# A change to a kernel

A Trainium2 kernel in raw Bass. Each change is traced through the code before it is run; then its result is given, and at the end why.

## The inputs

From the reference program:

~~~python
kernel_name = 'mk_xattn_ffn_d4_seqx_r4_0bbb23'
~~~

The reference program's inputs, by name, type and shape:

~~~text
x: float32 [4, 512, 256]
ctx_768: float32 [4, 64, 192]
L0_xattn_w_q: float32 [256, 1024]
L0_xattn_w_k: float32 [192, 1024]
L0_xattn_w_v: float32 [192, 1024]
L0_xattn_w_out: float32 [1024, 256]
L0_xattn_b_out: float32 [256]
L0_ffn_W1: float32 [256, 1024]
L0_ffn_b1: float32 [1024]
L0_ffn_A1: float32 [3, 256, 8]
L0_ffn_B1: float32 [3, 8, 1024]
L0_ffn_R1: float32 [256, 3]
L0_ffn_W2: float32 [1024, 256]
L0_ffn_b2: float32 [256]
L0_ffn_A2: float32 [3, 1024, 8]
L0_ffn_B2: float32 [3, 8, 256]
L0_ffn_R2: float32 [1024, 3]
L1_xattn_Wq: float32 [256, 256]
L1_xattn_bq: float32 [256]
L1_xattn_Wk: float32 [256, 192]
L1_xattn_bk: float32 [256]
L1_xattn_Wv: float32 [256, 192]
L1_xattn_bv: float32 [256]
L1_xattn_Wo: float32 [256, 256]
L1_xattn_bo: float32 [256]
L1_ffn_w1: float32 [1024, 256]
L1_ffn_conv_w: float32 [1024, 1, 3]
L1_ffn_conv_b: float32 [1024]
L1_ffn_w2: float32 [256, 1024]
L2_xattn_Wq: float32 [256, 256]
L2_xattn_bq: float32 [256]
L2_xattn_Wk: float32 [192, 256]
L2_xattn_bk: float32 [256]
L2_xattn_Wv: float32 [192, 256]
L2_xattn_bv: float32 [256]
L2_xattn_W1: float32 [256, 512]
L2_xattn_b1: float32 [512]
L2_xattn_W2: float32 [512, 256]
L2_xattn_b2: float32 [256]
L2_ffn_Wqkv: float32 [6, 256, 3072]
L2_ffn_q_scale: float32 [6, 64]
L2_ffn_k_scale: float32 [6, 64]
L2_ffn_Wo: float32 [6, 1024, 256]
L2_ffn_ln_g: float32 [6, 256]
L2_ffn_ln_b: float32 [6, 256]
L2_ffn_W1: float32 [6, 256, 1364]
L2_ffn_b1: float32 [6, 1364]
L2_ffn_W2: float32 [6, 682, 256]
L2_ffn_b2: float32 [6, 256]
L3_xattn_Wq: float32 [256, 256]
L3_xattn_bq: float32 [256]
L3_xattn_Wk: float32 [192, 256]
L3_xattn_bk: float32 [256]
L3_xattn_Wv: float32 [192, 256]
L3_xattn_bv: float32 [256]
L3_xattn_Wo: float32 [256, 256]
L3_xattn_bo: float32 [256]
L3_xattn_scale: float32 [1]
L3_ffn_routing_W: float32 [8, 256]
L3_ffn_expert_bias: float32 [8]
L3_ffn_sW1: float32 [256, 128]
L3_ffn_sb1: float32 [128]
L3_ffn_sW2: float32 [128, 256]
L3_ffn_sb2: float32 [256]
L3_ffn_rW1: float32 [8, 256, 128]
L3_ffn_rb1: float32 [8, 128]
L3_ffn_rW2: float32 [8, 128, 256]
L3_ffn_rb2: float32 [8, 256]
~~~

## The kernel

This version passes the check below. Parts that the changes do not touch are left out, as marked.

~~~python
from contextlib import ExitStack
import concourse.bass as bass
from concourse import mybir
F32 = mybir.dt.float32
BF16 = mybir.dt.bfloat16
F32R = mybir.dt.float32r
ALU = mybir.AluOpType
ACT = mybir.ActivationFunctionType
AX = mybir.AxisListType
P = 128
B = 4
T = 512
NT = T // P
D = 256
KD = D // P
# ... lines 16 to 25 left out
    pe.matmul(out, weights[0].bitcast(F32R), moving[0].bitcast(F32R), start=start, stop=False)
    pe.matmul(out, upper(weights[0]), moving[1], start=False, stop=False)
    return pe.matmul(out, weights[1], upper(moving[0]), start=False, stop=stop)
class Signal:
    def __init__(self, sem, per, ahead=0):
        self.sem, self.per, self.ahead = sem, per, ahead
    def at(self, it, k=0):
# ... lines 33 to 45 left out
class Section:
# ... lines 47 to 51 left out
    def sig(self, name, per=1, ahead=0):
        sem = self.ctx.enter_context(self.nc.semaphore(f"{self.name}_{name}"))
        self.numbers.append(sem.num)
        return Signal(sem, per, ahead)
# ... lines 56 to 61 left out
class LayerNorm:
    def __init__(self, s, K, ps, squares=None, banks=(0, 1)):
        self.K, self.ps = K, ps
# ... lines 65 to 85 left out
    def dve_center(self, dve, it, x_all_of):
        dve.wait_ge(self.mean_ready.sem, self.mean_ready.at(it, 1))
        mean = self.ps[:, self.mean_bank:self.mean_bank + 1, :].broadcast_to([P, KD, T])
        dve.tensor_tensor(self.xc[:, :, :], x_all_of, mean, ALU.subtract).then_inc(self.centered_ready.sem, 1)
    def dve_scale(self, dve, it):
        dve.wait_ge(self.rstd_ready.sem, self.rstd_ready.at(it, 1))
        rstd = self.rstd[:, :].rearrange("p (a t) -> p a t", a=1).broadcast_to([P, KD, T])
        dve.tensor_tensor(self.xn[:, :, :], self.xc[:, :, :], rstd, ALU.mult).then_inc(self.xn_ready.sem, 1)
# ... lines 94 to 96 left out
    def act_rstd(self, act, it):
# ... lines 98 to 100 left out
        act.activation(self.rstd[:, :], self.rstd[:, :], ACT.Exp, scale=-0.5).then_inc(self.rstd_ready.sem, 1)
def cross_attention(nc, K, name, H, hd, w, scale=1.0, scale_in=None, ffn=None):
# ... lines 103 to 108 left out
    VB = -(-A // BANK)
    VW = min(BANK, A)
# ... lines 111 to 116 left out
    Y_BANKS = (4, 5)
    V_BANKS = (5, 0)
    with ExitStack() as ctx:
        s = Section(nc, ctx, name)
        ps = ctx.enter_context(nc.psum_tensor(f"{name}_ps", [P, 8, BANK], F32))
# ... lines 122 to 149 left out
        wk_loaded, wv_loaded, wq_loaded, loaded = s.sig("wk_loaded"), s.sig("wv_loaded"), s.sig("wq_loaded"), s.sig("weights_loaded")
        vec_loaded = s.sig("vectors_loaded")
# ... lines 152 to 214 left out
        for b in range(B):
            lead.append(("val_in", b))
        lead += [("scale", 0)] + [("query", 0, c) for c in range(NC)] + [("mean", 1)]
        lead += [("chunk", 0, n) for n in range(NT * CH)]
        lead += [("var", 1), ("exact", 0, 0), ("maxturn", 0), ("scale", 1)]
        order = lead
# ... lines 221 to 223 left out
        def _(sp):
            def load(dst, src):
                n_loads[0] += 16
                sp.dma_start(dst, src).then_inc(loaded.sem, 16)
            def load_vector(dst, src):
                n_vectors[0] += 16
                sp.dma_start(dst, src).then_inc(vec_loaded.sem, 16)
# ... lines 231 to 256 left out
            sp.wait_ge(vec_loaded.sem, n_vectors[0])
            sp.wait_ge(loaded.sem, n_loads[0])
        @block.tensor
        def _(pe):
            def mean(b):
# ... lines 262 to 328 left out
            def maxturn(b):
# ... lines 330 to 353 left out
            def out(b, c):
                if b == 0 and c == 0:
                    pe.wait_ge(loaded.sem, n_loads[0])
                pe.wait_ge(ot_taken.sem, ot_taken.at(b, c + 1))
                for m in range(KD):
                    ins = pe.matmul(ps[:, Y_BANKS[m], :], wo[:, c, m * P:(m + 1) * P], oT[:, c, :],
# ... lines 360 to 362 left out
            def up(b, f):
                if b == 0 and f == 0:
                    pe.wait_ge(loaded.sem, n_loads[0])
# ... lines 366 to 373 left out
            def down(b, f):
                pe.wait_ge(h_taken.sem, h_taken.at(b, f + 1))
                for m in range(KD):
                    ins = pe.matmul(ps[:, Y_BANKS[m], :], w2[:, f, m * P:(m + 1) * P], hid[:, f, :],
# ... lines 378 to 380 left out
            for what, b, *at in order:
                if what == "mean":
                    mean(b)
                elif what == "var":
# ... lines 385 to 397 left out
                elif what == "maxturn":
                    maxturn(b)
# ... lines 400 to 405 left out
                elif what == "up":
                    up(b, *at)
                elif what == "down":
                    down(b, *at)
        @block.vector
        def _(dve):
# ... lines 412 to 418 left out
            def key(n):
                dve.wait_ge(k_ready.sem, n + 1)
                if n == 0:
                    dve.wait_ge(vec_loaded.sem, n_vectors[0])
                for i in range(KC):
                    c = n * KC + i
                    keys = ps[:, 2 + n % 2, i * B * KEYS:(i + 1) * B * KEYS].rearrange("p (b n) -> p b n", b=B)
                    for j in range(nh):
                        if biased:
                            ins = dve.tensor_scalar(kblk[:, :, c, j, :], keys, bk[:, c:c + 1], K.rows(hd, j), ALU.add, ALU.mult)
                        else:
                            ins = dve.tensor_scalar(kblk[:, :, c, j, :], keys, K.rows(hd, j), None, ALU.mult)
                ins.then_inc(k_taken.sem, 1)
            def query(b, c):
                dve.wait_ge(q_ready.sem, q_ready.at(b, c + 1))
                if scale_in is not None:
                    dve.tensor_scalar(qT[:, b % 2, c, :], ps[:, 2 + c % 2, :], bq[:, c:c + 1], qscale[:, 0:1],
                                      ALU.add, ALU.mult).then_inc(q_taken.sem, 1)
                else:
                    dve.tensor_scalar(qT[:, b % 2, c, :], ps[:, 2 + c % 2, :], bq[:, c:c + 1], None,
                                      ALU.add).then_inc(q_taken.sem, 1)
            def chunk(b, n):
                dve.wait_ge(s_ready.sem, s_ready.at(b, n + 1))
                at = n % CH * (BANK // KEYS)
                dve.tensor_reduce(mtok[:, n // CH, at:at + BANK // KEYS], ps[:, n % 2, :].rearrange("p (h n) -> p h n", n=KEYS),
                                  AX.X, ALU.max).then_inc(s_max.sem, 1)
            def value(b, j):
# ... lines 446 to 449 left out
                for a, part in enumerate(parts):
                    ins = dve.reciprocal(rec[:, j % 2, a * tiles:(a + 1) * tiles, :], part[:, :, :, hd])
                ins.then_inc(rec_ready.sem, 1)
                dve.wait_ge(rec_ready.sem, rec_ready.at(b, j + 1))
                for a, part in enumerate(parts):
# ... lines 455 to 457 left out
                    ins = dve.tensor_tensor(to, part[:, :, :, 0:hd], r.broadcast_to([P, tiles, 2, hd]), ALU.mult)
                ins.then_inc(o_norm.sem, 1)
            def update(b):
                dve.wait_ge(y_ready.sem, y_ready.at(b, 1))
                for m in range(KD):
                    xm = K.x[:, m, b, 1:T + 1]
                    ins = dve.scalar_tensor_tensor(out=xm, in0=ps[:, Y_BANKS[m], :], scalar=bo[:, m:m + 1], in1=xm,
                                                   op0=ALU.add, op1=ALU.add)
                ins.then_inc(x_done.sem, 1)
            for what, b, *at in order:
                if what == "mean":
                    ln.dve_center(dve, b, K.x[:, :, b, 1:T + 1])
                elif what == "scale":
# ... lines 471 to 477 left out
                elif what == "maxturn":
# ... lines 479 to 485 left out
        def _(act):
            act.preload_act_table_set("natural_log_exp_and_others")
            act.wait_ge(vclear.sem, 2)
            def val_in(b):
                act.wait_ge(v_ready.sem, v_ready.at(b, 1))
                for g in range(2):
                    half = slice(g * KEYS, (g + 1) * KEYS)
                    src = ps[half, V_BANKS[b % 2]:V_BANKS[b % 2] + VB, 0:VW].rearrange("p a (j g e) -> p (a j) g e", g=2, e=hd)
                    ins = act.activation(vblk[half, b, :, g * (hd + 1):g * (hd + 1) + hd], src[:, :, g, :], ACT.Copy)
# ... lines 495 to 501 left out
            def exponential(b, j):
# ... lines 503 to 505 left out
                act.activation(prob[:, j % 4, :], ps[:, ST_BANKS[j % 4], :], ACT.Exp, scale=scale).then_inc(p_ready.sem, 1)
            for what, b, *at in order:
                if what == "mean":
# ... lines 509 to 511 left out
                elif what == "var":
# ... lines 513 to 523 left out
                elif what == "up":
# ... lines 525 to 527 left out
def bitnet(nc, K, a):
    HID = 1024
    NH = HID // P
    MAGIC = 1.5 * 2 ** 23
    LN_BANK, MAX_BANK, SCALE_BANK, UP_BANKS, CONV_BANKS, Y_BANKS = 0, 1, 2, (4, 5), (6, 7), (3, 0)
    with ExitStack() as ctx:
        s = Section(nc, ctx, "l1f")
        ps = ctx.enter_context(nc.psum_tensor("l1f_ps", [P, 8, BANK], F32))
        ln = LayerNorm(s, K, ps, banks=(LN_BANK, LN_BANK))
        w = s.sb("weights", [P, 2, 2 * HID])
        wq = s.sb("weights_rounded", [P, 2, 2 * HID], BF16)
        wsum = s.sb("weight_sums", [P, 2])
        wmean = s.sb("weight_mean", [P, 2])
        winv = s.sb("weight_scale", [P, 2])
        cw = s.sb("conv_w", [P, NH, 3])
        cb = s.sb("conv_b", [P, NH])
        taps = s.sb("conv_diagonals", [P, NH, 3, P])
        run = s.sb("largest", [P, 3, T])
        amax = s.sb("act_max", [P, 2, NT])
        asc = s.sb("act_scale", [P, 2, NT])
        ainv = s.sb("act_step", [P, 2, NT])
        step_b = s.sb("act_step_spread", [P, 4, T])
        tmp = s.sb("rounding", [P, 2, T])
        xq = s.sb("x_rounded", [P, 2, KD, T], BF16)
        hq = s.sb("hidden_rounded", [P, NH, T], BF16)
# ... lines 553 to 559 stand in the diff
        sb_ready, st_ready = s.sig("scale_spread", 2), s.sig("step_ready", 2)
        xq_ready, hq_ready = s.sig("x_rounded", KD), s.sig("hidden_rounded", NH)
        up_ready, hp_ready, conv_ready, hs_ready = s.sig("up_ready", NH), s.sig("padded_ready", NH), s.sig("conv_ready", NH), s.sig("hidden_ready", NH)
        y_ready, x_done = s.sig("y_ready"), s.sig("x_done")
        w_step = s.sig("weight_step", 4)
        q_step = s.sig("scale_step", 2 * 4)
        r_step = s.sig("round_step", KD + NH)
        l_step = s.sig("largest_step", 3)
        y_step = s.sig("y_step")
        block = s.block()
        w1q = wq[:, 0, :].rearrange("p (k n) -> p k n", k=KD)
        w2q = wq[:, 1, :].rearrange("p (k n) -> p k n", k=NH)
# ... lines 572 to 580 stand in the diff
                extra[2].append(("scale", b + 1))
                extra[3].append(("maxturn", b + 1, 0))
                extra[4] += [("spread", b + 1, 0), ("round", b + 1, 0, 0), ("round", b + 1, 0, 1)]
            if b >= 2:
                extra[2] += [("down", b - 2, c) for c in range(NH)]
                extra[3].append(("update", b - 2))
            if b >= 1:
                extra[4].append(("maxturn", b - 1, 1))
# ... lines 589 to 606 stand in the diff
        order.append(("update", B - 1))
# ... lines 608 to 620 stand in the diff
            pool.wait_ge(vec_loaded.sem, 32)
            for c in range(NH):
                eye = K.ident[:, :].rearrange("p (a n) -> p a n", a=1).broadcast_to([P, 3, P])
                by = cw[:, c, :].rearrange("p (a n) -> p a n", n=1).broadcast_to([P, 3, P])
# ... lines 625 to 633 stand in the diff
                else:
                    pe.wait_ge(l_step.sem, l_step.at(b, 3))
                if QUANT[b, n]:
                    pe.wait_ge(st_ready.sem, QUANT[b, n])
                for t in range(NT):
                    ins = pe.transpose(ps[:, MAX_BANK, t * P:(t + 1) * P], run[:, n, t * P:(t + 1) * P], K.ident[:, :])
                ins.then_inc(mt_ready.sem, 1)
            def spread(b, n):
                pe.wait_ge(sc_ready.sem, QUANT[b, n] + 1)
                for (b0, n0), q in QUANT.items():
                    if q == QUANT[b, n] - 1:
                        done, per = (xq_ready, KD) if n0 == 0 else (hq_ready, NH)
                        pe.wait_ge(done.sem, done.at(b0, per))
                for t in range(NT):
# ... lines 648 to 653 left out
            def up(b, c):
# ... lines 655 to 661 left out
                    ins = pe.matmul(ps[:, UP_BANKS[c % 2], :], w1q[:, k, c * P:(c + 1) * P], xq[:, b % 2, k, :],
                                    start=k == 0, stop=k == KD - 1)
                ins.then_inc(up_ready.sem, 1)
            def conv(b, c):
                pe.wait_ge(hp_ready.sem, hp_ready.at(b, c + 1))
                if b == 0:
                    pe.wait_ge(taps_ready.sem, c + 1)
                if c >= 2 or b:
                    pe.wait_ge(hs_ready.sem, hs_ready.at(b, c - 1))
                for n in range(3):
                    ins = pe.matmul(ps[:, CONV_BANKS[c % 2], :], taps[:, c, n, :], hp[:, (b * NH + c) % 3, n:n + T],
                                    start=n == 0, stop=n == 2)
                ins.then_inc(conv_ready.sem, 1)
            def down(b, c):
# ... lines 676 to 682 stand in the diff
                pe.wait_ge(hq_ready.sem, hq_ready.at(b, c + 1))
                for m in range(KD):
                    ins = pe.matmul(ps[:, Y_BANKS[m], :], w2q[:, c, m * P:(m + 1) * P], hq[:, c, :],
                                    start=c == 0, stop=c == NH - 1)
                if c == NH - 1:
                    ins.then_inc(y_ready.sem, 1)
            for what, b, *at in order:
                if what == "mean":
                    if b:
                        pe.wait_ge(ln.log_ready.sem, b)
# ... lines 693 to 700 stand in the diff
                    spread(b, *at)
                elif what == "up":
                    up(b, *at)
                elif what == "conv":
                    conv(b, *at)
                elif what == "down":
                    down(b, *at)
# ... lines 708 to 722 stand in the diff
                ins.then_inc(sig.sem, 1)
                dve.wait_ge(sig.sem, counts[sig.sem.num])
            def weights(n):
                chained(w_step, dve.tensor_scalar(w[:, n, :], w[:, n, :], winv[:, n:n + 1], 1.0, ALU.mult, ALU.min))
                chained(w_step, dve.tensor_scalar(w[:, n, :], w[:, n, :], -1.0, MAGIC, ALU.max, ALU.add))
                dve.tensor_scalar(wq[:, n, :], w[:, n, :], MAGIC, None, ALU.subtract).then_inc(w_ready.sem, 1)
            def largest(b, half):
                dve.wait_ge(hs_ready.sem, hs_ready.at(b, (half + 1) * NH // 2))
                chunks = hs[:, b % 2, half * NH // 2:(half + 1) * NH // 2, :].rearrange("p c t -> p t c")
                chained(l_step, dve.tensor_reduce(run[:, 1 + half, :], chunks, AX.X, ALU.max, apply_absolute_value=True))
                if half:
                    chained(l_step, dve.tensor_tensor(run[:, 1, :], run[:, 1, :], run[:, 2, :], ALU.max))
            def scales(b, n):
                dve.wait_ge(mt_ready.sem, QUANT[b, n] + 1)
                chained(q_step, dve.tensor_reduce(amax[:, n, :], ps[:, MAX_BANK, :].rearrange("p (t n) -> p t n", n=P), AX.X, ALU.max))
                chained(q_step, dve.tensor_scalar(amax[:, n, :], amax[:, n, :], 1e-5, None, ALU.max))
                chained(q_step, dve.reciprocal(asc[:, n, :], amax[:, n, :]))
                dve.tensor_scalar(asc[:, n, :], asc[:, n, :], 127.0, None, ALU.mult)
                dve.tensor_scalar(ainv[:, n, :], amax[:, n, :], 1.0 / 127.0, None, ALU.mult).then_inc(sc_ready.sem, 1)
            def rounded(b, n, c):
                if c == 0:
                    dve.wait_ge(sb_ready.sem, QUANT[b, n] + 1)
                src = ln.xn[:, c, :] if n == 0 else hs[:, b % 2, c, :]
                dst = xq[:, b % 2, c, :] if n == 0 else hq[:, c, :]
                chained(r_step, dve.tensor_tensor(tmp[:, c % 2, :], src, ps[:, SCALE_BANK, :], ALU.mult))
                dve.tensor_scalar(dst, tmp[:, c % 2, :], MAGIC, MAGIC, ALU.add, ALU.subtract)\
                    .then_inc(xq_ready.sem if n == 0 else hq_ready.sem, 1)
            def up(b, c):
                i = b * NH + c
# ... lines 752 to 754 left out
                if c == 0:
                    dve.wait_ge(st_ready.sem, QUANT[b, 0] + 1)
                if i >= 3:
                    dve.wait_ge(conv_ready.sem, i - 2)
                dve.tensor_tensor(hp[:, i % 3, 1:T + 1], ps[:, UP_BANKS[c % 2], :], step_b[:, b % 2, :], ALU.mult)\
                    .then_inc(hp_ready.sem, 1)
            def update(b):
                dve.wait_ge(st_ready.sem, QUANT[b, 1] + 1)
                dve.wait_ge(y_ready.sem, y_ready.at(b, 1))
                for m in range(KD):
                    ins = dve.tensor_tensor(yt[:, m, :], ps[:, Y_BANKS[m], :], step_b[:, 2 + b % 2, :], ALU.mult)
                chained(y_step, ins)
                xb = K.x[:, :, b, 1:T + 1]
                dve.tensor_tensor(xb, xb, yt[:, :, :], ALU.add).then_inc(x_done.sem, 1)
            for what, b, *at in order:
                if what == "mean":
                    ln.dve_center(dve, b, K.x[:, :, b, 1:T + 1])
                elif what == "scale":
                    ln.dve_scale(dve, b)
# ... lines 774 to 793 stand in the diff
        def _(act):
# ... lines 795 to 805 stand in the diff
                elif what == "var":
                    if silu_last:
                        act.preload_act_table_set("natural_log_exp_and_others")
                        silu_last = False
                    ln.act_rstd(act, b)
                elif what == "spread":
# ... lines 812 to 817 stand in the diff
                    silu_last = True
def experts(nc, K, a):
    E, HID = 8, 128
    N = E + 1
    TS = 32
    LN_BANK, ROUTE_BANK, Y_BANKS, UP_BANKS, SPREAD_BANKS = 0, 1, (2, 3), (4, 5), (6, 7)
    with ExitStack() as ctx:
        s = Section(nc, ctx, "l3f")
        ps = ctx.enter_context(nc.psum_tensor("l3f_ps", [P, 8, BANK], F32))
        ln = LayerNorm(s, K, ps, banks=(LN_BANK, LN_BANK))
        normed = [ln.xn, s.sb("xn_other", [P, KD, T])]
        w1 = s.sb("w1", [P, N, KD, HID])
        w2 = s.sb("w2", [P, N, D])
        b1 = s.sb("b1", [P, N])
# ... lines 832 to 835 left out
        before = s.sb("index_before", [P, E * E])
# ... lines 837 to 845 left out
        cf = s.sb("weights", [P, NT, 2, TS])
# ... lines 847 to 850 left out
        route_loaded, loaded, down_loaded = s.sig("routing_loaded"), s.sig("up_weights_loaded"), s.sig("down_weights_loaded")
# ... lines 852 to 859 left out
        order = [("mean", 0), ("var", 0), ("scale", 0), ("logits", 0), ("soft", 0), ("best", 0)]
        for b in range(B):
            extra = {n: [] for n in range(N)}
            if b + 1 < B:
                extra[1], extra[2], extra[3] = [("mean", b + 1)], [("var", b + 1)], [("scale", b + 1)]
                extra[4], extra[6] = [("logits", b + 1), ("soft", b + 1)], [("best", b + 1)]
            order += [("up", b, 0), ("turn", b), ("up", b, 1), ("spread", b, 0)]
            for n in range(N):
                if n + 1 < N and n:
                    order.append(("up", b, n + 1))
                order.append(("down", b, n))
                if n % 2 == 0 and 0 < n < N - 1:
                    order.append(("spread", b, n // 2))
                order += extra[n]
            order += [("bias", b), ("update", b)]
        @block.sync
        def _(sp):
            for dst, src in ((rw[:, :, :], a["L3_ffn_routing_W"].rearrange("(k p) n -> p k n", p=P)),
                             (rbias[:, :], a["L3_ffn_expert_bias"].rearrange("(o n) -> o n", o=1).broadcast_to([P, E])),
                             (before[:, :], a["index_before"].rearrange("(o n) -> o n", o=1).broadcast_to([P, E * E]))):
                sp.dma_start(dst, src).then_inc(route_loaded.sem, 16)
            for dst, src in ((w1[:, E, :, :], a["L3_ffn_sW1"].rearrange("(k p) n -> p k n", p=P)),
                             (b1[:, 0:E], a["L3_ffn_rb1"]), (b1[:, E:N], a["L3_ffn_sb1"]),
                             (w1[:, 0:E, :, :], a["L3_ffn_rW1"].rearrange("e (k p) n -> p e k n", p=P))):
                sp.dma_start(dst, src).then_inc(loaded.sem, 16)
            sp.wait_ge(pads.sem, 1)
            for g in range(2):
                sp.dma_start(pick[g * TS:g * TS + E, :, :], a["pick"].rearrange("h (j g n) -> h j g n", g=2, n=P)[:, :, g, :])\
                    .then_inc(loaded.sem, 16)
            for dst, src in ((w2[:, E, :], a["L3_ffn_sW2"]), (w2[:, 0:E, :], a["L3_ffn_rW2"].rearrange("e p n -> p e n")),
                             (rb2[0:E, :], a["L3_ffn_rb2"][:, 0:P]), (rb2[TS:TS + E, :], a["L3_ffn_rb2"][:, P:D]),
                             (sb2[:, :], a["L3_ffn_sb2"])):
                sp.dma_start(dst, src).then_inc(down_loaded.sem, 16)
            sp.wait_ge(route_loaded.sem, 16 * 3)
            sp.wait_ge(loaded.sem, 16 * 6)
            sp.wait_ge(down_loaded.sem, 16 * 5)
        @block.tensor
        def _(pe):
# ... lines 898 to 912 left out
            def up(b, n):
                e = (n + E) % N
                if n == 0 and b == 0:
                    pe.wait_ge(loaded.sem, 16 * 6)
# ... lines 917 to 921 left out
            def spread(b, i):
# ... lines 923 to 930 left out
            def down(b, n):
                e = (n + E) % N
                if n == 0:
# ... lines 934 to 938 left out
                    src = hs[:, b * N % 3, :]
                else:
                    pe.wait_ge(hc_ready.sem, hc_ready.at(b, n))
                    src = hc[:, n % 2, :]
                for m in range(KD):
                    ins = pe.matmul(ps[:, Y_BANKS[m], :], w2[:, e, m * P:(m + 1) * P], src, start=n == 0, stop=False)
                ins.then_inc(down_done.sem, 1)
            def bias(b):
                for m in range(KD):
                    rows = slice(m * TS, (m + 1) * TS)
                    ins = pe.matmul(ps[:, Y_BANKS[m], :], rb2[rows, :], cfT[rows, b % 2, :], start=False, stop=True)
                ins.then_inc(y_ready.sem, 1)
            for what, b, *at in order:
                ln.sq = ln.xn = normed[b % 2]
                if what == "mean":
# ... lines 954 to 956 left out
                elif what == "var":
# ... lines 958 to 962 left out
                elif what == "up":
                    up(b, *at)
                elif what == "spread":
                    spread(b, *at)
                elif what == "down":
                    down(b, *at)
# ... lines 969 to 971 left out
        def _(dve):
# ... lines 973 to 981 left out
            def soft(b):
# ... lines 983 to 986 left out
                step(dve.tensor_tensor(lg[:, :, :], ps[:, ROUTE_BANK, 0:NT * E].rearrange("p (t e) -> p t e", e=E), bias, ALU.add))
                dve.scalar_tensor_tensor(out=ex[:, :, :], in0=lg[:, :, :], scalar=-1.0, in1=lg[:, :, :],
                                         op0=ALU.mult, op1=ALU.min).then_inc(na_ready.sem, 1)
                dve.wait_ge(explog_ready.sem, explog_ready.at(b, 1))
                step(dve.tensor_scalar(u[:, :, :], ex[:, :, :], 1.0, None, ALU.add))
                step(dve.tensor_scalar(tmp[:, :, :], u[:, :, :], -1.0, None, ALU.add))
                step(dve.tensor_tensor(tmp[:, :, :], ex[:, :, :], tmp[:, :, :], ALU.subtract))
                dve.wait_ge(explog_ready.sem, explog_ready.at(b, 2))
                step(dve.reciprocal(ex[:, :, :], u[:, :, :]))
                step(dve.tensor_tensor(tmp[:, :, :], tmp[:, :, :], ex[:, :, :], ALU.mult))
                step(dve.tensor_tensor(tmp[:, :, :], tmp[:, :, :], lu[:, :, :], ALU.add))
                dve.scalar_tensor_tensor(out=sp_[:, :, :], in0=lg[:, :, :], scalar=0.0, in1=tmp[:, :, :],
                                         op0=ALU.max, op1=ALU.add).then_inc(sp_ready.sem, 1)
            def best(b):
# ... lines 1001 to 1008 left out
                step(dve.tensor_tensor(eq[:, :, :], eq[:, :, :], tri, ALU.mult))
                step(dve.tensor_tensor(gt[:, :, :], gt[:, :, :], eq[:, :, :], ALU.add))
                step(dve.tensor_reduce(tmp[:, :, :], gt[:, :, :].rearrange("p t (e j) -> p (t e) j", j=E), AX.X, ALU.add))
                step(dve.tensor_scalar(tmp[:, :, :], tmp[:, :, :], 1.5, None, ALU.is_lt))
                for g in range(2):
                    ins = dve.tensor_tensor(cf[:, :, g, 0:E], sp_[:, :, :], tmp[:, :, :], ALU.mult)
                ins.then_inc(cf_ready.sem, 1)
            def weighted(b, n):
# ... lines 1017 to 1020 left out
                dve.tensor_tensor(hc[:, n % 2, :], hs[:, (b * N + n) % 3, :], ps[:, SPREAD_BANKS[(n + 1) % 2], :], ALU.mult)\
                    .then_inc(hc_ready.sem, 1)
            for what, b, *at in order:
                ln.sq = ln.xn = normed[b % 2]
                if what == "mean":
                    ln.dve_center(dve, b, K.x[:, :, b, 1:T + 1])
                elif what == "scale":
# ... lines 1028 to 1032 left out
                elif what == "up" and at[0]:
                    weighted(b, *at)
                elif what == "update":
                    dve.wait_ge(y_ready.sem, y_ready.at(b, 1))
                    for m in range(KD):
                        xm = K.x[:, m, b, 1:T + 1]
                        ins = dve.scalar_tensor_tensor(out=xm, in0=ps[:, Y_BANKS[m], :], scalar=sb2[:, m:m + 1], in1=xm,
                                                       op0=ALU.add, op1=ALU.add)
                    ins.then_inc(x_done.sem, 1)
        @block.scalar
        def _(act):
            logs = False
            for what, b, *at in order:
                ln.sq = ln.xn = normed[b % 2]
                if what == "mean":
                    ln.act_squares(act, b)
                elif what == "var":
# ... lines 1050 to 1066 left out
                elif what == "up":
                    n = at[0]
                    e = (n + E) % N
                    if n == 0 and b == 0:
                        act.wait_ge(loaded.sem, 16 * 6)
# ... lines 1072 to 1079 left out
def local_transformer(nc, K, a, saved):
# ... lines 1081 to 1092 left out
    with ExitStack() as ctx:
        s = Section(nc, ctx, "l2f")
        ps = ctx.enter_context(nc.psum_tensor("l2f_ps", [P, 8, BANK], F32))
# ... lines 1096 to 1204 left out
        def _(sp):
            def load_block(l, n, block, loaded, split):
# ... lines 1207 to 1212 left out
                sp.dma_start(to, source.rearrange("l (c p) n -> p (l c) n", p=rows)).then_inc(loaded[n % SLOTS].sem, 16)
# ... lines 1214 to 1261 left out
        def _(pe):
# ... lines 1263 to 1374 left out
            def up(it, f):
# ... lines 1376 to 1387 left out
            def down(it, f):
# ... lines 1389 to 1433 left out
        def _(dve):
# ... lines 1435 to 1458 left out
            def rotate(nxt, t, u):
# ... lines 1460 to 1473 left out
                dve.tensor_tensor(sn, swapped, sin, ALU.mult).then_inc(qk_taken.sem, 1)
                dve.tensor_reduce(ss[:, t % 2, u, :], sq[:, n % 2, :].rearrange("p (h d) -> p h d", d=hd),
                                  AX.X, ALU.add).then_inc(sum_ready.sem, 1)
            def maximum(it, h):
                dve.wait_ge(s_ready.sem, s_ready.at(it, h // 2 + 1))
                tiles = ps[:, h % 4, :].rearrange("p (t n) -> p t n", n=P)
                dve.tensor_reduce(negmax[:, h % 4, :], tiles, AX.X, ALU.max, negate=True).then_inc(s_max.sem, 1)
            def normalise(it, h):
                dve.wait_ge(p_ready.sem, p_ready.at(it, h + 1))
                tiles = prob[:, h // 2 % 2, h % 2 * T:(h % 2 + 1) * T].rearrange("p (n k) -> p n k", k=P)
                dve.reciprocal(den[:, h % 4, :], den[:, h % 4, :]).then_inc(rec_ready.sem, 1)
                dve.wait_ge(rec_ready.sem, rec_ready.at(it, h + 1))
                r = den[:, h % 4, :].rearrange("p (n e) -> p n e", e=1).broadcast_to([P, NT, P])
                dve.tensor_tensor(tiles, tiles, r, ALU.mult).then_inc(p_norm.sem, 1)
# ... lines 1488 to 1511 left out
            def rest(it, nxt):
                if nxt is not None:
                    dve.wait_ge(tab_ready.sem, tab_ready.at(nxt // B, 1))
                for name, *at in map(step, steps(nxt is not None, it is not None)):
# ... lines 1516 to 1519 left out
                    elif name == "norm":
                        t = at[0]
                        dve.wait_ge(sum_ready.sem, sum_ready.at(nxt, 4 * t + 4))
                        sums = ss[:, t % 2, :, :].rearrange("p u h -> p (u h)")
                        dve.tensor_scalar(sums, sums, 1e-24, None, ALU.max).then_inc(clamped.sem, 1)
# ... lines 1525 to 1533 left out
                    elif name == "xn":
# ... lines 1535 to 1538 left out
                        dve.scalar_tensor_tensor(out=ln.xc[:, k, :], in0=ln.xc[:, k, :], scalar=gb[:, 0, k:k + 1], in1=ln.rstd[:, :],
                                                 op0=ALU.mult, op1=ALU.mult).then_inc(scaled.sem, 1)
                    elif name == "xn_low":
                        k = at[0]
                        dve.wait_ge(xn_high.sem, xn_high.at(it, k + 1))
                        dve.scalar_tensor_tensor(out=xn_low[:, k, :], in0=ln.xc[:, k, :], scalar=gb[:, 1, k:k + 1], in1=xn[:, k, :],
                                                 op0=ALU.add, op1=ALU.subtract).then_inc(xn_split.sem, 1)
# ... lines 1546 to 1548 left out
                    elif name == "up":
# ... lines 1550 to 1553 left out
                        dve.scalar_tensor_tensor(out=gate[0:rows, :], in0=ps[0:rows, 1, :], scalar=b1[0:rows, 0, f:f + 1],
                                                 in1=gate[0:rows, :], op0=ALU.add, op1=ALU.mult).then_inc(hidden.sem, 1)
# ... lines 1556 to 1577 left out
            def enter(b):
# ... lines 1579 to 1582 left out
                dve.tensor_tensor(K.x[:, :, b, 1:T + 1], in_centered[b], r, ALU.mult).then_inc(entered.sem, 1)
# ... lines 1584 to 1620 left out
        def _(pool):
            def rest(nxt):
                for t in range(NT):
                    for u in range(4):
# ... lines 1625 to 1627 left out
                        pool.tensor_tensor(part, part, tsn[:, n % 2, :], ALU.add).then_inc(rope_ready.sem, 1)
                    pool.wait_ge(clamped.sem, clamped.at(nxt, t + 1))
                    sums, norms = (v[:, t % 2, :, :].rearrange("p u h -> p (u h)") for v in (ss, rn))
                    pool.tensor_tensor(norms, sums, exponent[:, :].broadcast_to([P, 32]), ALU.pow).then_inc(rn_ready.sem, 1)
                    pool.wait_ge(rope_ready.sem, rope_ready.at(nxt, 4 * t + 4))
                    pool.wait_ge(rn_ready.sem, rn_ready.at(nxt, t + 1))
                    for u in (turn_unit(t, j) for j in range(4)):
                        view = qk_tok[:, t % 2, u * BANK:(u + 1) * BANK].rearrange("p (h d) -> p h d", d=hd)
                        r = rn[:, t % 2, u, :].rearrange("p (h e) -> p h e", e=1).broadcast_to([P, 8, hd])
                        pool.tensor_tensor(view, view, r, ALU.mult).then_inc(tok_ready.sem, 1)
            def split_block(l, n, block, loaded, done):
# ... lines 1639 to 1642 left out
                pool.wait_ge(loaded[n % SLOTS].sem, loaded[n % SLOTS].at(l, 16 * (n // SLOTS + 1)))
                unit = K.one[0:rows, 0:1].rearrange("p (c n) -> p c n", c=1).broadcast_to([rows, c, width])
                pool.tensor_tensor(w.bitcast(F32R), raw, unit, ALU.mult).then_inc(done.sem, 1)
# ... lines 1646 to 1661 left out
        def _(act):
# ... lines 1663 to 1675 left out
            def turn(nxt, t, j):
                u = turn_unit(t, j)
                act.wait_ge(turned.sem, turned.at(nxt, 4 * t + j + 1))
                src = ps[:, turn_bank(t, j), :].rearrange("p (c n) -> p c n", c=4)
                at = 4 * (u % 2)
                if u < 2:
                    dst = qT[:, at:at + 4, t * P:(t + 1) * P]
                else:
                    dst = kT[:, at:at + 4, W + t * P:W + (t + 1) * P]
                act.activation(dst, src, ACT.Copy).then_inc(turn_taken.sem, 1)
# ... lines 1686 to 1739 left out
            def rstd(b):
# ... lines 1741 to 1743 left out
                act.activation(in_rstd[b], in_rstd[b], ACT.Exp, scale=-0.5).then_inc(in_rstd_ready.sem, 1)
# ... lines 1745 to 1768 left out
def mole(nc, K, a):
    E, R, HID = 3, 8, 1024
    NH = HID // P
# ... lines 1772 to 1774 left out
    RG = P // TS
    LN_BANK, LOW_BANK, Y_BANKS, UP_BANK = 0, 1, (2, 3), 4
    with ExitStack() as ctx:
        s = Section(nc, ctx, "l0f")
        ps = ctx.enter_context(nc.psum_tensor("l0f_ps", [P, 8, BANK], F32))
# ... lines 1780 to 1796 left out
        loaded, down_loaded, pads = s.sig("up_weights_loaded"), s.sig("down_weights_loaded"), s.sig("pads_cleared")
# ... lines 1798 to 1804 left out
        order = [("mean", 0), ("var", 0), ("scale", 0), ("low", 0, 0)]
# ... lines 1806 to 1814 left out
        def _(sp):
            sp.wait_ge(pads.sem, 1)
            sp.dma_start(ar1[:, :, :], a["L0_ffn_AR1"].rearrange("(k p) n -> p k n", p=P)).then_inc(loaded.sem, 16)
            sp.dma_start(w1[:, :, :], a["L0_ffn_W1"].rearrange("(k p) n -> p k n", p=P)).then_inc(loaded.sem, 16)
            for g in range(RG):
                src = a["L0_ffn_B1"].rearrange("e r (c g n) -> (e r) c g n", g=RG, n=P)[:, :, g, :]
                sp.dma_start(lb1[g * TS:g * TS + ER, :, :], src).then_inc(loaded.sem, 16)
            sp.dma_start(b1[:, :], a["L0_ffn_b1"]).then_inc(loaded.sem, 16)
            sp.dma_start(ar2[:, :, 0:AR], a["L0_ffn_AR2"].rearrange("(k p) n -> p k n", p=P)).then_inc(down_loaded.sem, 16)
            sp.dma_start(w2[:, :, :], a["L0_ffn_W2"].rearrange("(k p) n -> p k n", p=P)).then_inc(down_loaded.sem, 16)
            for m in range(KD):
                src = a["L0_ffn_B2"].rearrange("e r n -> (e r) n")[:, m * P:(m + 1) * P]
                sp.dma_start(lb2[m * TS:m * TS + ER, :], src).then_inc(down_loaded.sem, 16)
            sp.dma_start(b2[:, :], a["L0_ffn_b2"]).then_inc(down_loaded.sem, 16)
            sp.wait_ge(loaded.sem, 16 * 7)
            sp.wait_ge(down_loaded.sem, 16 * 5)
        @block.tensor
        def _(pe):
            def low(b, n):
                if n == 0:
                    pe.wait_ge(ln.xn_ready.sem, ln.xn_ready.at(b, 1))
                    if b == 0:
                        pe.wait_ge(loaded.sem, 16 * 7)
# ... lines 1838 to 1850 left out
            def low_parts(b):
                pe.wait_ge(zgT_ready.sem, zgT_ready.at(b, 1))
                pe.wait_ge(h_taken.sem, h_taken.at(b, NH))
# ... lines 1854 to 1865 left out
            def up(b, c):
# ... lines 1867 to 1877 left out
            def down(b, c):
# ... lines 1879 to 1959 left out
        def _(act):
            act.preload_act_table_set("natural_log_exp_and_others")
            for what, b, *at in order:
# ... lines 1963 to 1979 left out
                elif what == "lora":
                    half = at[0]
                    if b == 0:
                        act.wait_ge(loaded.sem, 16 * 7)
# ... lines 1984 to 1987 left out
def shape_constants():
# ... lines 1989 to 1994 left out
    at, key = np.arange(64)[:, None], np.arange(64)[None, :]
    own, before = np.where(key <= at, 0.0, -1e30), np.where(key >= at, 0.0, -1e30)
    odd = np.concatenate([before, own], 1)
    tiles = [np.concatenate([np.concatenate([own, before if t else np.full((64, 64), -1e30)], 1), odd], 0) for t in range(4)]
    both = np.concatenate(tiles, 1).astype(np.float32)
# ... lines 2000 to 2007 left out
    scale = (base[None, :].astype(np.float64) ** power[:, None]).astype(f)
# ... lines 2009 to 2021 left out
        self.mean = sb("mean_matrix", [P, P])
# ... lines 2023 to 2032 left out
        at = {64: 0, 32: 2, 16: 6}[hd] + j
        return self.headrows[:, at:at + 1]
def load_constants(nc, K, a):
    with ExitStack() as ctx:
        s = Section(nc, ctx, "start")
        loaded = s.sig("constants_loaded").sem
# ... lines 2039 to 2041 left out
        def _(sp):
            n = 0
            for k in range(KD):
                sp.dma_start(K.x[:, k, :, 1:T + 1], a["xT"][k * P:(k + 1) * P, :].rearrange("p (b t) -> p b t", b=B))\
                    .then_inc(loaded, 16)
                n += 16
            for dst, src in ((K.ident[:, :], a["ident"]), (K.headrows[:, :], a["headrows"]),
                             (mask[:, :, :], a["masks"].rearrange("p (h n) -> p h n", h=2))):
                sp.dma_start(dst, src).then_inc(loaded, 16)
                n += 16
            sp.wait_ge(loaded, n)
        @block.vector
        def _(dve):
# ... lines 2055 to 2058 left out
            dve.wait_ge(loaded, 16 * (KD + 3))
# ... lines 2060 to 2075 left out
        K = Constants(nc, ctx)
# ... lines 2077 to 2103 left out
def kernel(**inputs):
# ... lines 2105 to 2123 left out
    for n in "12":
        down = arrays.pop(f"L0_ffn_A{n}").transpose(1, 0, 2)
        arrays[f"L0_ffn_AR{n}"] = _np.concatenate([down.reshape(down.shape[0], -1), arrays.pop(f"L0_ffn_R{n}")], 1)
    arrays["L3_ffn_rb1"] = _np.ascontiguousarray(arrays["L3_ffn_rb1"].T)
    conv = arrays.pop("L1_ffn_conv_w").reshape(8, 128, 3)
# ... lines 2129 to 2144 left out
~~~

## The check

Each version is built for the chip and then run in the instruction-level simulator with its race detector on. The run must end, and the outputs must be finite and agree with the reference within bounds. A version can fail by a data race, a semaphore race, a deadlock, NaN or inf, wrong values, a read of memory that it has not written, or a refusal by the build. The simulator fills memory that was never written with NaN and refuses most reads of bytes that still belong to an earlier tile.

## Change 1, to the kernel above

~~~diff
--- before.py
+++ after.py
@@ -553,7 +553,7 @@
         hp = s.sb("hidden_padded", [P, 3, T + 2])
         hs = s.sb("hidden", [P, 2, NH, T])
         yt = s.sb("y_scaled", [P, KD, T])
-        loaded, vec_loaded = s.sig("weights_loaded", 16), s.sig("vectors_loaded", 16 * 2)
+        loaded, vec_loaded = [s.sig(f"w{n + 1}_loaded") for n in range(2)], s.sig("vectors_loaded", 16 * 2)
         ws_ready, wm_ready, wmean_ready = s.sig("weight_sums_ready"), s.sig("weight_means_ready"), s.sig("weight_means_taken")
         w_ready, taps_ready, pads = s.sig("weights_ready"), s.sig("taps_ready", NH), s.sig("pads_cleared")
         run_ready, mt_ready, sc_ready = s.sig("largest_ready"), s.sig("largest_turned", 2), s.sig("scales_ready", 2)
@@ -572,9 +572,9 @@
         def slots(b):
             extra = {c: [] for c in range(NH)}
             if b == 0:
-                extra[1].append(("weights", 0, 1))
+                extra[1] += [("wsum", 0, 1), ("wmean", 0, 1), ("weights", 0, 1)]
             else:
-                extra[1].append(("largest", b - 1))
+                extra[1].append(("largest", b - 1, 1))
             if b + 1 < B:
                 extra[0].append(("mean", b + 1))
                 extra[1].insert(0, ("var", b + 1))
@@ -589,18 +589,21 @@
                 extra[5] += [("spread", b - 1, 1)] + [("round", b - 1, 1, c) for c in range(3)]
                 extra[6] += [("round", b - 1, 1, c) for c in range(3, 6)]
                 extra[7] += [("round", b - 1, 1, c) for c in range(6, NH)]
+            if b + 1 < B:
+                extra[7] = [("up", b + 1, 0), ("up", b + 1, 1)] + extra[7] + [("largest", b, 0)]
+            else:
+                extra[5].insert(0, ("largest", b, 0))
             return extra
-        order = [("mean", 0), ("var", 0), ("scale", 0), ("maxturn", 0, 0), ("sums", 0), ("spread", 0, 0),
-                 ("round", 0, 0, 0), ("round", 0, 0, 1), ("weights", 0, 0)]
+        order = [("mean", 0), ("wsum", 0, 0), ("var", 0), ("scale", 0), ("maxturn", 0, 0), ("wmean", 0, 0), ("spread", 0, 0),
+                 ("weights", 0, 0), ("round", 0, 0, 0), ("round", 0, 0, 1), ("up", 0, 0), ("up", 0, 1)]
         for b in range(B):
             extra = slots(b)
-            order += [("up", b, 0), ("up", b, 1)]
             for c in range(NH):
                 order.append(("conv", b, c))
                 if c + 2 < NH:
                     order.append(("up", b, c + 2))
                 order += extra[c]
-        order += [("largest", B - 1)] + [("down", B - 2, c) for c in range(NH)] + [("maxturn", B - 1, 1), ("spread", B - 1, 1)]
+        order += [("largest", B - 1, 1)] + [("down", B - 2, c) for c in range(NH)] + [("maxturn", B - 1, 1), ("spread", B - 1, 1)]
         order += [("update", B - 2)]
         for c in range(NH):
             order += [("round", B - 1, 1, c), ("down", B - 1, c)]
@@ -608,13 +611,15 @@
         QUANT = {tuple(at): n for n, at in enumerate(at for what, *at in order if what == "maxturn")}
         @block.sync
         def _(sp):
-            for dst, src in ((w[:, 0, :].rearrange("p (k n) -> p k n", k=KD), a["L1_ffn_w1"].rearrange("(k p) n -> p k n", p=P)),
-                             (w[:, 1, :].rearrange("p (k n) -> p k n", k=NH), a["L1_ffn_w2"].rearrange("(k p) n -> p k n", p=P))):
-                sp.dma_start(dst, src).then_inc(loaded.sem, 16)
+            sp.dma_start(w[:, 0, :].rearrange("p (k n) -> p k n", k=KD), a["L1_ffn_w1"].rearrange("(k p) n -> p k n", p=P))\
+                .then_inc(loaded[0].sem, 16)
             for dst, src in ((cw[:, :, :], a["conv_w_columns"].rearrange("p (k n) -> p k n", k=NH)),
                              (cb[:, :], a["L1_ffn_conv_b"])):
                 sp.dma_start(dst, src).then_inc(vec_loaded.sem, 16)
-            sp.wait_ge(loaded.sem, 32)
+            sp.dma_start(w[:, 1, :].rearrange("p (k n) -> p k n", k=NH), a["L1_ffn_w2"].rearrange("(k p) n -> p k n", p=P))\
+                .then_inc(loaded[1].sem, 16)
+            for n in range(2):
+                sp.wait_ge(loaded[n].sem, 16)
             sp.wait_ge(vec_loaded.sem, 32)
         @block.gpsimd
         def _(pool):
@@ -625,9 +630,9 @@
                 pool.tensor_tensor(taps[:, c, :, :], eye, by, ALU.mult).then_inc(taps_ready.sem, 1)
         @block.tensor
         def _(pe):
-            def sums():
-                pe.wait_ge(ws_ready.sem, 1)
-                pe.matmul(ps[:, Y_BANKS[0], 0:2], K.mean[:, :], wsum[:, :], start=True, stop=True).then_inc(wm_ready.sem, 1)
+            def mean_of_weights(n):
+                pe.wait_ge(ws_ready.sem, n + 1)
+                pe.matmul(ps[:, Y_BANKS[n], 0:1], K.mean[:, :], wsum[:, n:n + 1], start=True, stop=True).then_inc(wm_ready.sem, 1)
             def maxturn(b, n):
                 if n == 0:
                     pe.wait_ge(run_ready.sem, run_ready.at(b, 1))
@@ -676,7 +681,7 @@
                 if c == 0:
                     if b == 0:
                         pe.wait_ge(w_ready.sem, 2)
-                        pe.wait_ge(wmean_ready.sem, 1)
+                        pe.wait_ge(wmean_ready.sem, 2)
                     else:
                         pe.wait_ge(x_done.sem, b)
                     pe.wait_ge(ln.log_ready.sem, min(b + 4, B))
@@ -693,8 +698,8 @@
                     ln.pe_mean(pe, lambda k: K.x[:, k, b, 1:T + 1])
                 elif what == "var":
                     ln.pe_var(pe, b)
-                elif what == "sums":
-                    sums()
+                elif what == "wmean":
+                    mean_of_weights(*at)
                 elif what == "maxturn":
                     maxturn(b, *at)
                 elif what == "spread":
@@ -708,15 +713,14 @@
         @block.vector
         def _(dve):
             dve.memset(hp[:, :, :], 0.0).then_inc(pads.sem, 1)
-            def sums():
-                dve.wait_ge(loaded.sem, 32)
-                for n in range(2):
-                    ins = dve.tensor_reduce(wsum[:, n:n + 1], w[:, n, :], AX.X, ALU.add, apply_absolute_value=True)
-                ins.then_inc(ws_ready.sem, 1)
-                dve.wait_ge(wm_ready.sem, 1)
-                chained(w_step, dve.tensor_scalar(wmean[:, :], ps[:, Y_BANKS[0], 0:2], 1.0 / HID, 1e-5, ALU.mult, ALU.max))
-                dve.reciprocal(winv[:, :], wmean[:, :]).then_inc(wmean_ready.sem, 1)
-                dve.wait_ge(wmean_ready.sem, 1)
+            def sum_of_weights(n):
+                dve.wait_ge(loaded[n].sem, 16)
+                dve.tensor_reduce(wsum[:, n:n + 1], w[:, n, :], AX.X, ALU.add, apply_absolute_value=True).then_inc(ws_ready.sem, 1)
+            def mean_of_weights(n):
+                dve.wait_ge(wm_ready.sem, n + 1)
+                chained(w_step, dve.tensor_scalar(wmean[:, n:n + 1], ps[:, Y_BANKS[n], 0:1], 1.0 / HID, 1e-5, ALU.mult, ALU.max))
+                dve.reciprocal(winv[:, n:n + 1], wmean[:, n:n + 1]).then_inc(wmean_ready.sem, 1)
+                dve.wait_ge(wmean_ready.sem, n + 1)
             counts = {}
             def chained(sig, ins):
                 counts[sig.sem.num] = counts.get(sig.sem.num, 0) + 1
@@ -774,20 +778,20 @@
                     dve.wait_ge(ln.xn_ready.sem, ln.xn_ready.at(b, 1))
                     dve.tensor_reduce(run[:, 0, :], ln.xn[:, :, :].rearrange("p k t -> p t k"), AX.X, ALU.max,
                                       apply_absolute_value=True).then_inc(run_ready.sem, 1)
-                elif what == "sums":
-                    sums()
+                elif what == "wsum":
+                    sum_of_weights(*at)
+                elif what == "wmean":
+                    mean_of_weights(*at)
                 elif what == "weights":
                     weights(*at)
                 elif what == "largest":
-                    largest(b, 1)
+                    largest(b, *at)
                 elif what == "maxturn":
                     scales(b, *at)
                 elif what == "round":
                     rounded(b, *at)
                 elif what == "up":
                     up(b, *at)
-                elif what == "conv" and at[0] == 5:
-                    largest(b, 0)
                 elif what == "update":
                     update(b)
         @block.scalar
@@ -795,11 +799,10 @@
             silu_last = True
             def step(b, n):
                 act.wait_ge(sb_ready.sem, QUANT[b, n] + 1)
-                if QUANT[b, n] == 0:
-                    act.wait_ge(wmean_ready.sem, 1)
+                if b == 0:
+                    act.wait_ge(wmean_ready.sem, n + 1)
                 act.activation(step_b[:, 2 * n + b % 2, :], ps[:, MAX_BANK, :], ACT.Copy, scale=wmean[:, n:n + 1])\
                     .then_inc(st_ready.sem, 1)
-            act.wait_ge(vec_loaded.sem, 32)
             for what, b, *at in order:
                 if what == "mean":
                     ln.act_squares(act, b)
@@ -812,6 +815,8 @@
                     step(b, *at)
                 elif what == "conv":
                     c = at[0]
+                    if b == 0 and c == 0:
+                        act.wait_ge(vec_loaded.sem, 32)
                     act.wait_ge(conv_ready.sem, conv_ready.at(b, c + 1))
                     act.activation(hs[:, b % 2, c, :], ps[:, CONV_BANKS[c % 2], :], ACT.Silu, bias=cb[:, c:c + 1])\
                         .then_inc(hs_ready.sem, 1)
~~~

### Trace

1. Hunks, in order.
 - Signals: `loaded` becomes two semaphores, `w1_loaded` and `w2_loaded`.
 - `slots`: `wsum`, `wmean` and `weights` of n=1 go into `extra[1]` of b=0. `largest` takes a half. The first two ups of b+1 go into `extra[7]` of b, with `largest(b, 0)` behind them (or first in `extra[5]` for the last b).
 - Lead: `sums` is split. `wsum(0)` follows `mean`, `wmean(0)` follows `maxturn`, and `weights(0)` precedes the rounds.
 - Sync: the w2 load moves after the vector loads.
 - PE: `sums` becomes `mean_of_weights(n)`, which writes column 0 of bank `Y_BANKS[n]`.
 - `down`: the wait on `wmean_ready` goes from 1 to 2.
 - Vector: `sum_of_weights` and `mean_of_weights`, on wsum, wmean and winv by column.
 - Scalar: `step` waits `wmean_ready` >= n+1 when b == 0. The vec_loaded wait moves to conv (0,0).

2. Loads. Each of `loaded[0]` and `loaded[1]` gets one DMA of 16. `dve.wait_ge(loaded[n].sem, 16)` therefore waits for the full count of one DMA, which the Trainium skill's DMA page gives as the only value meaning that all data landed. `vec_loaded` still totals 32. Scalar's first use of cb is the Silu bias of conv (0,0), and the moved wait stands directly before it. Closed.

3. Does the moved `up(b+1, 0)` overwrite a live `hp` slot? Take b=0: up(1,0) has i=8, slot 2, whose last reader is conv 5. The line `dve.wait_ge(conv_ready.sem, i - 2)` asks for 6, so convs 0..5 are done. up(1,1) has i=9, slot 0, and asks for 7. PE issues conv (0,7) before these ups, so the counts can be met. For the last trip, up(3,1) has i=25, slot 1, last reader conv 22, and the wait is 23. Closed.

4. Are the inputs of the early ups ready? xq of b+1 comes from `("round", b + 1, 0, 0)` and `("round", b + 1, 0, 1)` in `extra[4]` of b, before `extra[7]`. The step tile comes from `("spread", b + 1, 0)` in the same slot, and the vector engine waits `st_ready >= QUANT[b, 0] + 1`. For b=0 the ups follow both rounds and `weights(0)` in the lead. PE's own waits in `up` are among lines left out. In order position, every producer precedes. No cycle appears.

5. Does the early up let Silu overwrite `hs` that a late round still reads? conv (b+1, 0) writes `hs[:, (b+1)%2, 0, :]`, previously read by `round(b-1, 1, 0)`. In b's list that round stands in `extra[5]`, ahead of the ups in `extra[7]`. Its read goes through `chained(r_step, ...)`, which waits for completion on the vector engine. The rounds c=6,7 now come after up(b+1,1), but chunk 6 is overwritten only after conv (b+1,6), which needs `hp_ready` of up (b+1,6), later on the vector engine than those rounds. Closed for middle trips such as b=2, where the rounds of batch 1 read half 1 and conv (3,c) writes half 1.

6. `largest` halves and `run`. Order on the vector engine is (0,0) at the end of `extra[7]` of 0, (0,1) in `extra[1]` of 1, (1,0) at the end of `extra[7]` of 1, and so on. Each batch gives l_step 1 + 2 = 3, agreeing with `l_step.at(b, 3)`. The write of `run[:, 1, :]` by largest(1,0) must follow PE's transposes of maxturn(0,1), which sits in `extra[4]` of 1. The vector engine's `scales(0, 1)` there waits `mt_ready`. For the last batch, `largest(3,0)` is in `extra[5]`, after `extra[4]`. Closed.

7. Weight means, n=0. PE writes `ps[:, Y_BANKS[0], 0:1]`, bank 3, after `ws_ready >= 1`; the vector engine reads it after `wm_ready >= 1`. Nothing else uses bank 3 until `down`, which now waits `wmean_ready >= 2`. `wsum[:, 1:2]` and `wsum[:, 0:1]` are different bytes, so the second reduction does not touch the first matmul's operand. `step(0, 0)` waits for 1, `step(0, 1)` for 2. Closed.

8. Weight means, n=1. Here `Y_BANKS[1]` is taken from `Y_BANKS = (3, 0)`, so the matmul goes to bank 0. `LN_BANK` is also 0, and `ln = LayerNorm(s, K, ps, banks=(LN_BANK, LN_BANK))` puts both mean and variance there. Is bank 0 free at that point?
 For b=0, `extra[0]` is `mean(1)` and `extra[1]` is `var(1)` (from `insert(0, ...)`), then `wsum(0,1)`, `wmean(0,1)`, `weights(0,1)`. So PE runs `ln.pe_var(pe, 1)` into bank 0 and next reaches the n=1 matmul, `start=True`, into bank 0 column 0. Its only printed wait is `pe.wait_ge(ws_ready.sem, 2)`.

9. Who reads bank 0 in between? The scalar engine's `ln.act_rstd(act, 1)`, whose log precedes the printed Exp. Its first lines are left out, but its use of the bank shows in the waits that guard it. PE's mean has `pe.wait_ge(ln.log_ready.sem, b)` before rewriting the bank, and `down` has `pe.wait_ge(ln.log_ready.sem, min(b + 4, B))` before using `Y_BANKS`. Neither stands before the new matmul: mean(1) waited for log count 1, whereas batch 1's log raises it to 2.

10. Could `ws_ready >= 2` order it indirectly? The second increment is the reduction of `w[:, 1, :]`. Before it the vector engine has run dve_center(1), waiting on `mean_ready`, and up(0,2) and up(0,3), waiting on `up_ready`, `st_ready` 1 and conv counts. The printed waits do not depend on batch 1's log. The vector engine's wait on `rstd_ready` for batch 1 comes in `dve_scale`, placed in `extra[2]`, after `wmean(0,1)`. PE's preceding conv (0,1) and up (0,3) precede var(1) on PE, so they cannot wait for a log that follows it. No path orders the log's read before the matmul.

11. What does the overlap mean? PE writes column 0 of bank 0 on all partitions while the scalar engine reads the whole bank's variance. The bytes of column 0 conflict, and the skill's PSUM page says that two engines on one bank and quadrant at once collide whichever addresses are used. The scalar engine also carries a table switch before this log (`preload_act_table_set` when `silu_last`), so its read can be late. If the matmul came first, token 0 of batch 1 would get a wrong rstd as well.

12. Remaining places. The vector engine's later read of bank 0 waits `wm_ready >= 2`. mean(2), the next write, follows conv (1,0) on PE, which needs `hp_ready` of up (1,0); the vector engine issues that after it waited `wmean_ready`. So the read of the new value closes against the matmul and mean(2). `chained` is defined after `mean_of_weights` but before the loop that calls it, so the name resolves.

13. Weighing: the early ups, the split `largest` and the split loads hold. The one fault is the n=1 matmul into LN_BANK, between variance of batch 1 and its log, with no wait on `log_ready` 2. It is unordered on every schedule, so the race detector is expected to report it before any wrong value reaches an output. The forecast is a data race on PSUM bank 0.

Verdict before the run: it fails with a data race (chance of passing: 5 in 100).

### Result

The version failed with a data race.

~~~text
PsumBankConflict: PSUM bank conflict (core 0): PE WRITE(l1f_ps) and the earlier Activation READ(l1f_ps) both use PSUM bank 0, partitions 0-31, and nothing orders them: the earlier instruction is Activation instruction #232 and engine PE is only synchronized with Activation instructions through #230.
Prior Instruction I-3921 : ACT Activation wait:S[l1f_var_ready]>=2 out=[dt.float32@l1f_rstd_set:[[512, 128], [1, 512]]] in=[dt.float32@l1f_ps_set:[[4096, 128], [1, 512]], dt.float32@eps_set:[[1, 128], [1, 1]], 1, 0] func=ActivationFunctionType.Ln  update:S[l1f_log_ready]++1
Current Instruction I-3022 :  PE Matmult wait:S[l1f_weight_sums_ready]>=2 out=[dt.float32@l1f_ps_set:[[4096, 128], [1, 1]]] in=[dt.float32@l1f_weight_sums_set+1:[[2, 128], [1, 1]], dt.float32@mean_matrix_set:[[128, 128], [1, 128]]] start_tensor_calc=True stop_tensor_calc=True tile_size=(128, 128) tile_position=(0, 0)  update:S[l1f_weight_means_ready]++1
~~~

## Trying a fix

Steps 8 to 11 found it. The `Ln` waiting on `l1f_var_ready` >= 2 is batch 1's log, Activation #232. The matmul waiting on `l1f_weight_sums_ready` >= 2 writes the same bank 0, ordered only through #230. The n=1 mean needs a bank that LayerNorm never uses.

~~~diff
--- before.py
+++ after.py
@@ -633,5 +633,5 @@
             def mean_of_weights(n):
                 pe.wait_ge(ws_ready.sem, n + 1)
-                pe.matmul(ps[:, Y_BANKS[n], 0:1], K.mean[:, :], wsum[:, n:n + 1], start=True, stop=True).then_inc(wm_ready.sem, 1)
+                pe.matmul(ps[:, Y_BANKS[0], 0:1], K.mean[:, :], wsum[:, n:n + 1], start=True, stop=True).then_inc(wm_ready.sem, 1)
             def maxturn(b, n):
                 if n == 0:
@@ -719,5 +719,5 @@
             def mean_of_weights(n):
                 dve.wait_ge(wm_ready.sem, n + 1)
-                chained(w_step, dve.tensor_scalar(wmean[:, n:n + 1], ps[:, Y_BANKS[n], 0:1], 1.0 / HID, 1e-5, ALU.mult, ALU.max))
+                chained(w_step, dve.tensor_scalar(wmean[:, n:n + 1], ps[:, Y_BANKS[0], 0:1], 1.0 / HID, 1e-5, ALU.mult, ALU.max))
                 dve.reciprocal(winv[:, n:n + 1], wmean[:, n:n + 1]).then_inc(wmean_ready.sem, 1)
                 dve.wait_ge(wmean_ready.sem, n + 1)
~~~

Both means now use bank 3, which only `down` shares. The second matmul waits `ws_ready` >= 2; the vector engine issues that reduction after `chained` has waited for the read of the first mean, so reuse of column 0 is ordered. `down` waits `wmean_ready` >= 2, after the second read. No count changes. What remains is a second fault among the early ups or the split `largest`, where left-out waits matter; the printed ones look sufficient. Chance of passing: 88 in 100.

The patched version passed the check.

The run confirms that the bank conflict is gone and that no other fault shows in the check; the patched version was not run on a chip. The patch cures the fault, adds no wait and keeps the whole split. The statement before the run that the n=1 mean "needs" another bank is too strict: by the printed lines, a wait of PE on `ln.log_ready` >= 2 before the second matmul would also order the pair, though that was not run. The forecast's "which only `down` shares" is false: the vector engine's `update` also reads bank 3 through `ps[:, Y_BANKS[m], :]`.

## Why change 1 failed

The deciding rule, from the Trainium skill's PSUM page, is that two engines on one bank and quadrant must be ordered, whatever the address. Before the change one matmul in the lead wrote both means to `ps[:, Y_BANKS[0], 0:2]`, outside the LayerNorm's bank. On a chip, by that page, an actual overlap raises `PSUM_COLLISION` with wrong reads; whether it occurs depends on the timing.

The trace in hindsight. The forecast was right, and steps 8 to 10 decided it. One detail of step 10 is wrong: of the printed waits in the vector engine's `up`, the one on `st_ready` stands only at c == 0, so at up(0,0), and the one on `conv_ready` only from i = 3, so at up(0,3) and not at up(0,2). The conclusion of step 10 stands, because none of these waits depends on batch 1's log. Step 9 inferred the Ln's read from the `log_ready` guards because the first lines of `act_rstd` are left out; the message confirms it. Steps 4 and 10 speak of `up`, whose waits are partly left out; the message confirms the missing order that step 10 argued. The patched version keeps the early ups, the split `largest` and the split loads, which supports steps 2 to 6 under the checker.

To carry over. When a change adds or redirects a PSUM write, resolve it to its bank number, through a tuple such as `Y_BANKS` too, and list the bank's other users at that point of the order. The write needs an order against every access of another engine to the same bank and quadrant, read or write, even if only one column is touched; where the other engine still has to read older data there, the write must come after that read completes.
